# A change to a kernel

A Trainium2 kernel in raw Bass. Each change is traced through the code before it is run; then its result is given, and at the end why.

## The inputs

From the reference program:

~~~python
kernel_name = 'mk_conv_seq_d4_conv_nchw256_r2_b2a622'
~~~

The reference program's inputs, by name, type and shape:

~~~text
x: float32 [4, 128, 32, 32]
L0_conv_Wq: float32 [32, 128]
L0_conv_Wk: float32 [32, 128]
L0_conv_Wv: float32 [32, 128]
L0_conv_Wp: float32 [128, 32]
L1_conv_w1: float32 [32, 128]
L1_conv_bn1_g: float32 [32]
L1_conv_bn1_b: float32 [32]
L1_conv_bn1_m: float32 [32]
L1_conv_bn1_v: float32 [32]
L1_conv_woff: float32 [27, 32, 3, 3]
L1_conv_boff: float32 [27]
L1_conv_w2: float32 [32, 32, 3, 3]
L1_conv_dcn_b: float32 [32]
L1_conv_bn2_g: float32 [32]
L1_conv_bn2_b: float32 [32]
L1_conv_bn2_m: float32 [32]
L1_conv_bn2_v: float32 [32]
L1_conv_w3: float32 [128, 32]
L1_conv_bn3_g: float32 [128]
L1_conv_bn3_b: float32 [128]
L1_conv_bn3_m: float32 [128]
L1_conv_bn3_v: float32 [128]
L2_conv_wq: float32 [16, 128]
L2_conv_bq: float32 [16]
L2_conv_wk: float32 [16, 128]
L2_conv_bk: float32 [16]
L2_conv_wv: float32 [128, 128]
L2_conv_bv: float32 [128]
L2_conv_gamma: float32 [1, 128, 1, 1]
L3_conv_gn_w: float32 [128]
L3_conv_gn_b: float32 [128]
L3_conv_Wq: float32 [128, 128]
L3_conv_bq: float32 [128]
L3_conv_Wk: float32 [128, 128]
L3_conv_bk: float32 [128]
L3_conv_Wv: float32 [128, 128]
L3_conv_bv: float32 [128]
L3_conv_Wp: float32 [128, 128]
L3_conv_bp: float32 [128]
~~~

## The kernel

This version passes the check below. Parts that the changes do not touch are left out, as marked.

~~~python
import numpy as np
import concourse.bass as bass
from concourse import mybir
from contextlib import ExitStack
BATCH, C, H, W = 4, 128, 32, 32
N = H * W
P = 128
TILES = N // P
ROWS = P // W
HALF = 512
R = 32
QK2 = C // 8
TAPS = 9
CORNERS = 4
GROUP = C // 32
EPS = 1e-5
CELLS = H + 1
TABLE = CELLS * CELLS
TCHUNKS = -(-TABLE // P)
TLAST = TABLE - (TCHUNKS - 1) * P
YX = 2 * TAPS
OFFS = 3 * TAPS
TAPS_A_TURN = 3
TURNS = TAPS // TAPS_A_TURN
TR = TAPS_A_TURN * R
ROUND = 1.5 * 2 ** 23
PIECES = ((TCHUNKS - 1,), range(0, 4), range(4, 8))
PLACES = ((0, 0), (0, 1), (1, 0), (1, 1))
COLUMNS = [
    ("ident", P), ("wq0", P), ("wk0", P), ("wv0", R), ("wp0", P), ("ones", 1),
    ("ones0", R), ("dsum", 1),
    ("w1", P), ("bn_g", 3), ("bn_b", 3), ("bn_m", 3), ("bn_v", 3), ("dcn_b", 1),
    ("woff", 4 * R), ("boff", 1), ("osum", OFFS), ("base", TILES * YX), ("w2", TURNS * P), ("w3", P),
# ... lines 34 to 41 left out
WIDTH = _at
FIRST = AT["w1"][0]
def build(nc, x_dram, weights_dram, out_dram):
    fp32, fp32r, bf16, int32 = mybir.dt.float32, mybir.dt.float32r, mybir.dt.bfloat16, mybir.dt.int32
    ALU, ACT, X = mybir.AluOpType, mybir.ActivationFunctionType, mybir.AxisListType.X
# ... lines 47 to 49 left out
    with ctx:
        def sb(name, shape, dt=fp32):
            return ctx.enter_context(nc.sbuf_tensor(name, shape, dt))
        def sem(name):
            return ctx.enter_context(nc.semaphore(name))
        tables = [nc.dram_tensor(f"cell_table{n}", (TABLE, CORNERS * R), fp32).ap() for n in range(2)]
        wts = sb("wts", [P, WIDTH])
        def wt(name, rows=P):
            a, b = AT[name]
            return wts[0:rows, a:b]
        ident = wt("ident")
        xall = sb("xall", [P, BATCH, N])
        xcur = x2 = sb("xcur_x2", [P, N])
# ... lines 63 to 91 left out
        rows_all = sb("rows_all", [P, BATCH, TILES * TAPS], int32)
        rows_cur = sb("rows_cur", [P, 2, TILES * TAPS], int32)
        corner_w = sb("corner_w", [P, BATCH, TILES, TAPS * CORNERS])
        got = sb("got", [P, TILES, TAPS, CORNERS * R])
        weighed = sb("weighed", [P, TAPS, CORNERS * R])
        samples = sb("samples", [P, 2, TAPS * R])
        samplesT = sb("samplesT", [TR, TURNS, N])
        stats = sb("stats", [P, 2, 6])
        mom = sb("mom", [P, 2])
# ... lines 101 to 103 left out
        gstd = sb("gstd", [P, 1])
        table_load = sb("table_load", [P, 1])
        gscale = sb("gscale", [P, 1])
        gbias = sb("gbias", [P, 1])
# ... lines 108 to 120 left out
        def pb(name, width):
            return ctx.enter_context(nc.psum_tensor(name, [P, width], fp32))
# ... lines 123 to 176 left out
        w2_mm = sem("w2_mm")
        h2_high = sem("h2_high")
        h2_split = sem("h2_split")
        w3_mm = sem("w3_mm")
        x2_added = sem("x2_added")
        x2_copied = sem("x2_copied")
        mom_ready = sem("mom_ready")
        g_mm = sem("g_mm")
        gvar_ready = sem("gvar_ready")
        gstd_ready = sem("gstd_ready")
        gaff_ready = sem("gaff_ready")
        h3_ready = sem("h3_ready")
        q3_mm = sem("q3_mm")
        q3_ready = sem("q3_ready")
        k3_mm = sem("k3_mm")
        k3_ready = sem("k3_ready")
        v3_mm = sem("v3_mm")
        v3_ready = sem("v3_ready")
        s3_mm = sem("s3_mm")
        max3_done = sem("max3_done")
        exp3_done = sem("exp3_done")
        inv3_done = sem("inv3_done")
        pt_mm = sem("pt_mm")
        pt_dve = sem("pt_dve")
        pt_act = sem("pt_act")
        o3_mm = sem("o3_mm")
        o3_norm = sem("o3_norm")
        ot3_mm = sem("ot3_mm")
        y_ready = sem("y_ready")
        y_out = sem("y_out")
        block = ctx.enter_context(nc.Block())
        def halves(bank):
            return [(bank[:, h * HALF:(h + 1) * HALF], slice(h * HALF, (h + 1) * HALF)) for h in range(2)]
        def quarter(c, n=1):
            return slice(c * R, (c + n) * R)
        @block.sync
        def _(sp):
            sp.dma_start(wts[:, 0:FIRST], weights_dram[:, 0:FIRST]).then_inc(weights0_in, 16)
            for b in range(1, BATCH):
                sp.dma_start(xall[:, b, :], x_view[b]).then_inc(x_in[b], 16)
            tab_pair = tabS[:, :, :, :].rearrange("p (a n) k d -> p a n k d", n=2)
            with sp.Fori(0, BATCH // 2) as i:
                for n, table in enumerate(tables):
                    sp.wait_ge(tab_copied, 6 * i + 3 * n + 3)
                    sp.sem_inc(sp_go, 1)
                    sp.wait_ge(table_free, 2 * i + n + 1)
                    sp.sem_inc(sp_go, 1)
                    sp.dma_start(table[0:(TCHUNKS - 1) * P, :].rearrange("(k p) d -> p k d", p=P),
                                 tab_pair[:, bass.ds(i, 1), n, 0:TCHUNKS - 1, :].rearrange("p a k d -> p (a k) d"))\
                        .then_inc(tab_out[n], 16)
                    sp.dma_start(table[(TCHUNKS - 1) * P:TABLE, :],
                                 tab_pair[0:TLAST, bass.ds(i, 1), n, TCHUNKS - 1, :].rearrange("p a d -> p (a d)"))\
                        .then_inc(tab_out[n], 16)
            with sp.Fori(0, BATCH - 1) as i:
                sp.wait_ge(y_ready, i + 2)
                sp.sem_inc(sp_go, 1)
                sp.dma_start(out_view[bass.ds(i, 1), :, :].rearrange("b c n -> (b c) n"), y[:, :]).then_inc(y_out, 16)
            for h in range(2):
                at = slice(h * HALF, (h + 1) * HALF)
                sp.wait_ge(y_ready, BATCH + 1 + h)
                sp.dma_start(out_view[BATCH - 1, :, at], y[:, at]).then_inc(y_out, 16)
            sp.wait_ge(y_out, 16 + 16 * (BATCH + 1))
            for n in range(2):
                sp.wait_ge(tab_out[n], 16 * BATCH)
        @block.gpsimd
        def _(pool):
            rows_pair = rows_all[:, :, :].rearrange("p (a n) k -> p a n k", n=2)
            with pool.Fori(0, BATCH // 2) as i:
                for n, table in enumerate(tables):
                    pool.wait_ge(rows_ready, 2 * i + n + 1)
                    nc.gpsimd.tensor_copy(rows_cur[:, n, :], rows_pair[:, bass.ds(i, 1), n, :].rearrange("p a k -> p (a k)"))\
                        .then_inc(rows_copied, 1)
                    pool.wait_ge(rows_copied, 2 * i + n + 1)
                    pool.wait_ge(tab_out[n], 32 * i + 32)
                    for t in range(TILES):
                        pool.wait_ge(slot_free, 2 * TILES * i + TILES * n + t + 1)
                        pool.sem_inc(pool_go, 1)
                        for k in range(TAPS):
                            at = t * TAPS + k
                            nc.gpsimd.indirect_dma_start(
                                got[:, t, k, :], None, table,
                                bass.IndirectOffsetOnAxis(ap=rows_cur[:, n, at:at + 1], axis=0)).then_inc(got_sem[t], 16)
        @block.tensor
        def _(pe):
            def project(to, w, x, done):
                for bank, at in halves(to):
                    last = nc.tensor.matmul(bank, w, x[:, at], start=True, stop=True)
                last.then_inc(done, 1)
            def scores(L, i, t, bank):
                for to, at in halves(bank):
                    last = nc.tensor.matmul(to, q_stack[0:3 * R, t * P:(t + 1) * P], k_stack[0:3 * R, at],
                                            start=True, stop=True)
                last.then_inc(s_mm[L], 1)
            def shift_rows(L, i, bank):
                pe.wait_ge(shift_ready[L], i + 1)
                for t in range(TILES):
                    last = nc.tensor.matmul(bank[3 * R:4 * R, t * P:(t + 1) * P], shift[:, t, :], ident16[:, :],
                                            start=True, stop=True)
                last.then_inc(shift_mm[L], 1)
            def shifted_scores(L, i, j, bank):
                for to, at in halves(bank):
                    last = nc.tensor.matmul(to, k_stack[:, j * P:(j + 1) * P], q_stack[:, at], start=True, stop=True)
                last.then_inc(t_mm[L], 1)
            def weigh_values(L, t, to, width):
                for j in range(TILES):
                    last = nc.tensor.matmul(to, expT[:, j, t * P:(t + 1) * P], vT[:, j, C - width:C + 1],
                                            start=j == 0, stop=j == TILES - 1)
                last.then_inc(o_mm[L], 1)
            def l0_project(i):
                pe.wait_ge(x_ready[0], i + 1)
                project(xq, wt("wq0"), xcur, q_mm[0])
                project(yy, wt("wk0"), xcur, k_mm[0])
            def l0_values_in(i, h):
                for j in range(h * TILES // 2, (h + 1) * TILES // 2):
                    last = nc.tensor.matmul(xo[:, j * R:(j + 1) * R], xcur[:, j * P:(j + 1) * P], wt("wv0"),
                                            start=True, stop=True)
                if h:
                    last.then_inc(v_mm[0], 1)
            def l0_scores(i, t):
                if t == 0:
                    pe.wait_ge(q_ready[0], i + 1)
                    pe.wait_ge(k_ready[0], i + 1)
                if t >= 2:
                    pe.wait_ge(max_done[0], TILES * i + t - 1)
                scores(0, i, t, (xs, ys)[t % 2])
            def l0_shift(i):
                pe.wait_ge(max_done[0], TILES * i + TILES - 1)
                shift_rows(0, i, xs)
            def l0_shifted(i, j):
                if j == 0:
                    pe.wait_ge(shift_done[0], i + 1)
                    pe.wait_ge(max_done[0], TILES * i + TILES)
                if j >= 2:
                    pe.wait_ge(exp_done[0], TILES * i + j - 1)
                shifted_scores(0, i, j, (ys, xs)[j % 2])
            def l0_parts(to, g, v):
                for bank, at in halves(to):
                    for c in range(4):
                        j = g * 4 + c
                        last = nc.tensor.matmul(bank[quarter(c), :], v(j), expT[:, j, at],
                                                start=g == 0, stop=g == TILES // 4 - 1)
                return last
            def l0_denominators(i, g, pair):
                pe.wait_ge(exp_done[0], TILES * i + (TILES if g else TILES - 1 if pair is ys else TILES // 2))
                last = l0_parts(pair, g, lambda j: wt("ones0"))
                if g:
                    last.then_inc(d4_mm, 1)
            def l0_values(i):
                l0_parts(xs, 0, lambda j: vT[:, j, C - R:C])
                l0_parts(xs, 1, lambda j: vT[:, j, C - R:C]).then_inc(o_mm[0], 1)
            def l0_end(i, samples_too):
                pe.wait_ge(d4_copied, i + 1)
                for t in range(TILES):
                    last = nc.tensor.matmul(ys[:, t:t + 1], d4[:, t * P:(t + 1) * P], wt("dsum"), start=True, stop=True)
                last.then_inc(d_mm, 1)
                pe.wait_ge(o4_copied, i + 1)
                project(xs, wt("wp0"), o4, wp_mm)
                if samples_too:
                    l1_turn(0, 2, xo)
                pe.wait_ge(inv0_done, i + 1)
                for t in range(TILES):
                    last = nc.tensor.matmul(ys[:, t * P:(t + 1) * P], inv[:, t:t + 1].to_broadcast([P, P]), ident,
                                            start=True, stop=True)
                last.then_inc(inv0_mm, 1)
                if samples_too:
                    l1_turn(0, 3, xo)
            def l1_conv1(i, h, bank, pieces=(0, 1)):
                for piece in pieces:
                    at = piece * HALF // 2
                    last = nc.tensor.matmul(bank[:, at:at + HALF // 2], wt("w1"),
                                            xall[:, bass.ds(i, 1), h * HALF + at:h * HALF + at + HALF // 2]
                                            .rearrange("p b n -> p (b n)"), start=True, stop=True)
                if 1 in pieces:
                    last.then_inc(conv1_mm, 1)
            def l1_offsets(i, h):
                pe.wait_ge(cells_done, 2 * CORNERS * i + 2 * CORNERS)
                for n, (a, b) in enumerate(PLACES):
                    last = nc.tensor.matmul((yt, yo)[h][quarter(n), :], wt("woff")[:, quarter(n)],
                                            cells[:, h * H // 2 + a:(h + 1) * H // 2 + a, b:b + W],
                                            start=True, stop=True)
                last.then_inc(off4_mm, 1)
            def l1_offsets_turn(i, part, bank):
                if part == 0:
                    pe.wait_ge(off4_copied, 2 * i + 2)
                for t in range(2 * part, 2 * part + 2):
                    last = nc.tensor.matmul(bank[:, t * OFFS:(t + 1) * OFFS], offs4[:, t * P:(t + 1) * P], wt("osum"),
                                            start=True, stop=True)
                if part == 3:
                    last.then_inc(off_mm, 1)
            def l1_table(i, n, bank):
                flat = cells[:, :, :].rearrange("p a b -> p (a b)")
                for k in PIECES[n]:
                    rows = P if k < TCHUNKS - 1 else TLAST
                    last = nc.tensor.transpose(bank[0:rows, k % 4 * P:(k % 4 + 1) * P],
                                               flat[:, k * P:k * P + rows], ident)
                last.then_inc(tab_mm, 1)
            def l1_turn(i, t, bank):
                pe.wait_ge(sample_ready, TILES * i + t + 1)
                if t:
                    pe.wait_ge(st_copied, TILES * i + t)
                for g in range(TURNS):
                    last = nc.tensor.transpose(bank[0:TR, g * P:(g + 1) * P], samples[:, t % 2, g * TR:(g + 1) * TR], ident)
                last.then_inc(st_mm, 1)
            def l1_conv2(i, h):
                pe.wait_ge(st_copied, TILES * i + (TILES // 2) * (h + 1))
                bank, at = halves(ys)[h]
                for g in range(TURNS):
                    last = nc.tensor.matmul(bank, wt("w2", TR)[:, g * P:(g + 1) * P], samplesT[:, g, at],
                                            start=g == 0, stop=g == TURNS - 1)
                if h:
                    last.then_inc(w2_mm, 1)
            def l1_conv3(i):
                pe.wait_ge(h2_split, i + 1)
                project(ys, w3_stack[:, :], h2_stack, w3_mm)
            def l2_q(i):
                pe.wait_ge(x_ready[2], i + 1)
                project(ys, wt("wq2"), x2, q_mm[2])
            def l2_k(i):
                project(xq, wt("wk2"), x2, k_mm[2])
            def l2_v(i):
                for j in range(TILES):
                    last = nc.tensor.matmul(xs[:, j * C:(j + 1) * C], x2[:, j * P:(j + 1) * P], wt("wv2"),
                                            start=True, stop=True)
                last.then_inc(v_mm[2], 1)
            def l2_scores(i, t):
                if t == 0:
                    pe.wait_ge(q_ready[2], i + 1)
                    pe.wait_ge(k_ready[2], i + 1)
                if t >= 2:
                    pe.wait_ge(max_done[2], TILES * i + t - 1)
                scores(2, i, t, (xq, xs)[t % 2])
            def l2_shifted(i, j):
                if j == 0:
                    pe.wait_ge(shift_done[2], i + 1)
                if j >= 2:
                    pe.wait_ge(exp_done[2], TILES * i + j - 1)
                shifted_scores(2, i, j, (xs, xq)[j % 2])
            def l2_values(i, t):
                if t == 0:
                    pe.wait_ge(exp_done[2], TILES * i + TILES)
                if t >= 2:
                    pe.wait_ge(o_norm, (TILES - 1) * i + t - 1)
                weigh_values(2, t, (xo, xp)[t % 2][:, 0:C + 1], C)
            def l2_end(i, h):
                for t in range(h * TILES // 2, (h + 1) * TILES // 2):
                    if t < TILES - 1:
                        pe.wait_ge(o_norm, (TILES - 1) * i + t + 1)
                    else:
                        pe.wait_ge(o_last, i + 1)
                    last = nc.tensor.transpose(xs[:, t * P:(t + 1) * P], oT[:, t, :], ident)
                last.then_inc(ot_mm, 1)
            def l3_groups(i):
                pe.wait_ge(mom_ready, i + 1)
                nc.tensor.matmul(yo[:, 0:2], wt("gavg"), mom[:, :], start=True, stop=True).then_inc(g_mm, 1)
            def l3_project(i):
                pe.wait_ge(h3_ready, 2 * i + 1)
                project(yy, wt("wq3"), h3, q3_mm)
            def l3_k(i):
                project(ys, wt("wk3"), h3, k3_mm)
            def l3_values_in(i, h):
                if h == 0:
                    pe.wait_ge(q3_ready, i + 1)
                for j in range(h * TILES // 2, (h + 1) * TILES // 2):
                    last = nc.tensor.matmul(yy[:, j * C:(j + 1) * C], h3[:, j * P:(j + 1) * P], u3[:, :],
                                            start=True, stop=True)
                if h:
                    last.then_inc(v3_mm, 1)
            def l3_scores(i, t, pair):
                if t == 0:
                    pe.wait_ge(k3_ready, i + 1)
                for to, at in halves(pair):
                    last = nc.tensor.matmul(to, q3[:, t * P:(t + 1) * P], k3[:, at], start=True, stop=True)
                last.then_inc(s3_mm, 1)
            def l3_turn(i, t, h, bank):
                if h and bank is yt:
                    pe.wait_ge(pt_dve, TILES * i + t + 1)
                elif not h:
                    pe.wait_ge(exp3_done, TILES * i + t + 1)
                    if t == 0:
                        pe.wait_ge(v3_ready, i + 1)
                for j in range(TILES // 2):
                    at = (h * TILES // 2 + j) * P
                    last = nc.tensor.transpose(bank[:, j * P:(j + 1) * P], probs[:, t % 2, at:at + P], ident)
                last.then_inc(pt_mm, 1)
            def l3_values(i, t):
                pe.wait_ge(pt_act, TILES * i + t + 1)
                pe.wait_ge(pt_dve, TILES * i + t + 1)
                if t:
                    pe.wait_ge(o3_norm, TILES * i + t)
                for j in range(TILES):
                    last = nc.tensor.matmul(yo[:, 0:C], probsT[:, j * P:(j + 1) * P], v3T[:, j, :],
                                            start=j == 0, stop=j == TILES - 1)
                last.then_inc(o3_mm, 1)
            def l3_end(i, first, end):
                pe.wait_ge(o3_norm, TILES * i + end)
                for t in range(first, end):
                    last = nc.tensor.transpose(ys[:, t * P:(t + 1) * P], o3T[:, t, :], ident)
                last.then_inc(ot3_mm, 1)
            def first_loop_step(a, b, following, samples_too=False):
                if b is not None:
                    pe.wait_ge(x1_ready, b + 1)
                    pe.wait_ge(q_ready[0], a + 1)
                    l1_conv1(b, 0, xp)
                for t in range(TILES):
                    l0_scores(a, t)
                    if t in (4, 5):
                        l0_values_in(a, t - 4)
                    if b is not None and t in (1, 2):
                        l1_conv1(b, 1, yo, (t - 1,))
                    if b is not None and t == 6:
                        l1_offsets(b, 0)
                if b is not None:
                    l1_offsets(b, 1)
                l0_shift(a)
                if b is not None:
                    l1_offsets_turn(b, 0, xp)
                    l1_offsets_turn(b, 1, xp)
                    l1_offsets_turn(b, 2, xp)
                for j in range(TILES):
                    l0_shifted(a, j)
                    if b is not None and j == 1:
                        l1_offsets_turn(b, 3, xp)
                    if b is not None and j == 4:
                        pe.wait_ge(v_ready[0], a + 1)
                        l1_table(b, 0, xo)
                    if b is not None and j in (5, 6):
                        l1_table(b, j - 4, (yt, yo)[j - 5])
                pe.wait_ge(v_ready[0], a + 1)
                if b is not None:
                    pe.wait_ge(off_read, b + 1)
                    pe.wait_ge(tab_copied, 3 * b + 1)
                for g in range(2):
                    l0_denominators(a, g, ys if samples_too else xq)
                if samples_too:
                    l1_turn(0, 0, xo)
                l0_values(a)
                if samples_too:
                    l1_turn(0, 1, xo)
                l0_end(a, samples_too)
                if b is not None:
                    pe.wait_ge(tab_copied, 3 * b + 3)
                if following is not None:
                    l0_project(following)
            def second_loop_step(a, b, c):
                L3, L2, SAMPLES = a is not None, b is not None, c is not None
                turn_banks = (yt, yt) if L2 else (yt, xp)
                if L2:
# ... lines 524 to 625 left out
            pe.wait_ge(weights0_in, 16)
            l0_project(0)
            first_loop_step(0, None, 1)
            pe.wait_ge(weights_in, 16)
# ... lines 630 to 634 left out
            l1_conv1(BATCH - 1, 0, yt)
            nc.tensor.matmul(ys[:, 0:C], wt("wvT3"), wt("wp3"), start=True, stop=True)
            nc.tensor.matmul(ys[:, C:2 * C], wt("bv3"), wt("wp3"), start=True, stop=True).then_inc(setup_pe, 1)
            l1_turn(0, 5, xo)
            l1_conv1(BATCH - 1, 1, yo)
# ... lines 640 to 655 left out
        def _(act):
            def copy(to, bank):
                return nc.scalar.activation(to, bank, ACT.Copy)
            def exponentials(L, i, j, bank):
                act.wait_ge(t_mm[L], TILES * i + j + 1)
                nc.scalar.activation(expT[:, j, :], bank[:, :], ACT.Exp).then_inc(exp_done[L], 1)
            def shift_copy(L, i, bank):
                act.wait_ge(shift_mm[L], i + 1)
                copy(q_stack[quarter(3), :], bank[quarter(3), :]).then_inc(shift_done[L], 1)
            def l0_project(i):
                act.wait_ge(q_mm[0], i + 1)
                nc.scalar.activation(q_stack[0:3 * R, :], xq[0:3 * R, :], ACT.Copy, scale=float(R) ** -0.5)\
                    .then_inc(q_high[0], 1)
                act.wait_ge(k_mm[0], i + 1)
                copy(k_stack[0:3 * R, :], yy[0:3 * R, :]).then_inc(k_high[0], 1)
            def l0_values_in(i):
                act.wait_ge(v_mm[0], i + 1)
                copy(vT[:, :, C - R:C], xo[:, 0:TILES * R].rearrange("p (j r) -> p j r", r=R)).then_inc(v_ready[0], 1)
            def l0_end(i):
                act.wait_ge(o_mm[0], i + 1)
                copy(o4, xs[:, :]).then_inc(o4_copied, 1)
            def l0_projected(i):
                act.wait_ge(wp_mm, i + 1)
                copy(x1_part, xs[:, :]).then_inc(wp_copied, 1)
            def l0_next(i):
                copy(xcur[:, :], xall[:, bass.ds(i, 1), :].rearrange("p b n -> p (b n)")).then_inc(x_ready[0], 1)
            def l1_cells(i, h, bank):
                act.wait_ge(conv1_mm, 2 * i + h + 1)
                for c in range(CORNERS):
                    dy, dx = c // 2, c % 2
                    at = slice(1 - dy + h * H // 2, 1 - dy + (h + 1) * H // 2)
                    nc.scalar.activation(cells[quarter(c), at, 1 - dx:1 - dx + W],
                                         bank[quarter(c), :].rearrange("p (a b) -> p a b", b=W), ACT.Relu,
                                         bias=bn_t[quarter(c), 0:1], scale=bn_s[quarter(c), 0:1]).then_inc(cells_done, 1)
            def l1_offsets(i, h):
                act.wait_ge(off4_mm, 2 * i + h + 1)
                nc.scalar.activation(offs4[:, h * HALF:(h + 1) * HALF], (yt, yo)[h][:, :], ACT.Identity,
                                     bias=wt("boff")).then_inc(off4_copied, 1)
            def l1_mask(i):
                act.wait_ge(off_read, i + 1)
                nc.scalar.activation(mexp[:, :, :], offs[:, :, YX:OFFS], ACT.Exp, scale=-1.0).then_inc(mask_exp, 1)
            def l1_table(i, n, bank):
                act.wait_ge(tab_mm, 3 * i + n + 1)
                first, chunks = PIECES[n][0], len(PIECES[n])
                rows = P if first < TCHUNKS - 1 else TLAST
                to = tabS[0:rows, bass.ds(i, 1), first:first + chunks, :].rearrange("p i k d -> p (i k) d")
                copy(to, bank[0:rows, 0:chunks * P].rearrange("p (k d) -> p k d", d=P)).then_inc(tab_copied, 1)
            def l1_turn(i, t, bank):
                act.wait_ge(st_mm, TILES * i + t + 1)
                copy(samplesT[:, :, t * P:(t + 1) * P],
                     bank[0:TR, 0:TURNS * P].rearrange("p (g n) -> p g n", g=TURNS)).then_inc(st_copied, 1)
            def l1_conv2(i):
                act.wait_ge(w2_mm, i + 1)
                for to in (h2_full, h2_stack):
                    nc.scalar.activation(to[:, :], ys[:, :], ACT.Relu, bias=bn_t[:, 1:2], scale=bn_s[:, 1:2])\
                        .then_inc(h2_high, 1)
            def l1_end(i):
                act.wait_ge(x2_added, i + 1)
                nc.scalar.activation(x2[:, :], x2_sum[:, :], ACT.Relu, bias=bn_t[:, 2:3]).then_inc(x_ready[2], 1)
            def l1_keep(i):
                copy(xall[:, bass.ds(i, 1), :].rearrange("p b n -> p (b n)"), x2[:, :]).then_inc(x2_copied, 1)
            def l2_q(i):
                act.wait_ge(q_mm[2], i + 1)
                nc.scalar.activation(q_stack[0:3 * R, :], ys[0:3 * R, :], ACT.Identity, bias=wt("bq2")[0:3 * R, :])\
                    .then_inc(q_high[2], 1)
            def l2_k(i):
                act.wait_ge(k_mm[2], i + 1)
                nc.scalar.activation(k_stack[0:3 * R, :], xq[0:3 * R, :], ACT.Identity, bias=wt("bk2")[0:3 * R, :])\
                    .then_inc(k_high[2], 1)
            def l2_values(i, t):
                act.wait_ge(inv2_done, TILES * i + t + 1)
                nc.scalar.activation(oT[:, t, :], (xo, xp)[t % 2][:, 0:C], ACT.Copy, scale=inv[:, t:t + 1])\
                    .then_inc(o_norm, 1)
            def l3_deviation(i):
                act.wait_ge(gvar_ready, i + 1)
                nc.scalar.activation(gstd[:, :], gvar[:, :], ACT.Sqrt).then_inc(gstd_ready, 1)
            def l3_norm(i):
                act.wait_ge(gaff_ready, i + 1)
                nc.scalar.activation(h3[:, :], x3[:, :], ACT.Identity, bias=gbias[:, :], scale=gscale[:, :])\
                    .then_inc(h3_ready, 1)
            def l3_residual(i):
                act.wait_ge(y_out, 16 * i + 16)
                nc.scalar.activation(x3s[:, :], x3[:, :], ACT.Identity, bias=bp3s[:, :], scale=2.0 ** -0.5)\
                    .then_inc(h3_ready, 1)
            def l3_q(i):
                act.wait_ge(q3_mm, i + 1)
                nc.scalar.activation(q3[:, :], yy[:, :], ACT.Identity, bias=bq3s[:, :], scale=float(C) ** -0.5)\
                    .then_inc(q3_ready, 1)
            def l3_k(i):
                act.wait_ge(k3_mm, i + 1)
                nc.scalar.activation(k3[:, :], ys[:, :], ACT.Identity, bias=wt("bk3")).then_inc(k3_ready, 1)
            def l3_exp(i, t, pair):
                act.wait_ge(max3_done, TILES * i + t + 1)
                if t >= 2:
                    act.wait_ge(pt_mm, 2 * TILES * i + 2 * (t - 1))
                nc.scalar.activation(probs[:, t % 2, :], pair[:, :], ACT.Exp, bias=neg_max3[:, t:t + 1],
                                     accum_out=denom3[:, t:t + 1]).then_inc(exp3_done, 1)
            def l3_turn(i, t, bank):
                act.wait_ge(pt_mm, 2 * TILES * i + 2 * t + 2)
                copy(probsT[:, HALF:N], bank[:, :]).then_inc(pt_act, 1)
            def l3_values(i, t):
                act.wait_ge(o3_mm, TILES * i + t + 1)
                act.wait_ge(inv3_done, TILES * i + t + 1)
                nc.scalar.activation(o3T[:, t, :], yo[:, 0:C], ACT.Copy, scale=inv3[:, t:t + 1]).then_inc(o3_norm, 1)
            def first_loop_step(a, b, following, samples_too=False):
                if b is not None:
                    l1_cells(b, 0, xp)
                    l1_cells(b, 1, yo)
                l0_values_in(a)
                if b is not None:
                    for h in range(2):
                        l1_offsets(b, h)
                shift_copy(0, a, xs)
                for j in range(TILES):
                    exponentials(0, a, j, (ys, xs)[j % 2])
                    if b is not None and j == 5:
                        l1_mask(b)
                        l1_table(b, 0, xo)
                if b is not None:
                    l1_table(b, 1, yt)
                    l1_table(b, 2, yo)
                if samples_too:
                    l1_turn(0, 0, xo)
                if following is not None:
                    l0_next(following)
                l0_end(a)
                if samples_too:
                    l1_turn(0, 1, xo)
                l0_projected(a)
                if samples_too:
                    l1_turn(0, 2, xo)
                    l1_turn(0, 3, xo)
                if following is not None:
                    l0_project(following)
            def second_loop_step(a, b, c):
                L3, L2, SAMPLES = a is not None, b is not None, c is not None
                if L3:
                    nc.scalar.activation(table_load[:, :], wt("ones0")[:, 0:1], ACT.Sqrt)
                if L2:
                    l2_q(b)
                if L3:
                    l3_deviation(a)
                    l3_norm(a)
                if L2:
                    l2_k(b)
                if L3:
                    l3_q(a)
                    l3_k(a)
                if L2:
                    l1_keep(b)
                if L3:
                    l3_residual(a)
                    l3_exp(a, 0, ys)
                if SAMPLES and not L3:
                    l1_turn(c, 0, yo)
                    l1_turn(c, 1, yo)
                start = 4 if L3 else 2
                for t in range(TILES):
                    if L3 and t:
                        l3_values(a, t - 1)
                    if L2 and not L3 and t == 2:
                        for piece, bank in enumerate((ys, yt, yo)):
                            l1_table(BATCH - 1, piece, bank)
                    if L2 and t == 3:
                        shift_copy(2, b, xq)
                    if SAMPLES and t > 3:
                        l1_turn(c, t - start, yo)
                    if L3:
                        l3_turn(a, t, yt if L2 else xp)
                    if L2 and 3 <= t < 7:
                        exponentials(2, b, 2 * t - 6, xs)
                    if L3 and t + 1 < TILES:
                        l3_exp(a, t + 1, (ys if L2 else (ys, xs)[(t + 1) % 2]))
                    if L2 and 3 <= t < 7:
                        exponentials(2, b, 2 * t - 5, xq)
                if L2:
                    l2_values(b, 0)
                    l2_values(b, 1)
                if L3:
                    l3_values(a, TILES - 1)
                if SAMPLES:
                    l1_turn(c, TILES - start, yt)
                if L3 and SAMPLES:
                    l1_turn(c, 5, yt)
                if L2:
                    for n in range(2, TILES - 1):
                        l2_values(b, n)
                        if SAMPLES and L3 and n == 4:
                            l1_turn(c, 6, yt)
                            l1_turn(c, 7, yt)
                            l1_conv2(c)
                        if SAMPLES and not L3 and n == 3:
                            l1_turn(c, 7, yt)
                        if SAMPLES and not L3 and n == 4:
                            l1_conv2(c)
                if SAMPLES:
                    l1_end(c)
            act.dma_start(xall[:, 0, :], x_view[0]).then_inc(x_in[0], 16)
            act.dma_start(wts[:, FIRST:WIDTH], weights_dram[:, FIRST:WIDTH]).then_inc(weights_in, 16)
            act.wait_ge(weights0_in, 16)
            l0_project(0)
            act.wait_ge(x_in[1], 16)
            first_loop_step(0, None, 1)
            act.wait_ge(setup_dve, 1)
            nc.scalar.activation(bn_std[:, :], bn_std[:, :], ACT.Sqrt).then_inc(setup_sqrt, 1)
            act.wait_ge(setup_dve, 2)
            for b in range(2, BATCH):
                act.wait_ge(x_in[b], 16)
            with act.Fori(0, BATCH - 2) as i:
                first_loop_step(i + 1, i, i + 2)
            first_loop_step(BATCH - 1, BATCH - 2, None, samples_too=True)
            l1_turn(0, 4, xo)
            l1_cells(BATCH - 1, 0, yt)
            act.wait_ge(setup_pe, 1)
            for n, to in enumerate((u3, bvp3)):
                copy(to[:, :], ys[:, n * C:(n + 1) * C]).then_inc(setup_act, 1)
            l1_turn(0, 5, xo)
            l1_turn(0, 6, xo)
            l1_cells(BATCH - 1, 1, yo)
            l1_turn(0, 7, xo)
            l1_conv2(0)
            for h in range(2):
                l1_offsets(BATCH - 1, h)
            l1_end(0)
            l1_mask(BATCH - 1)
            second_loop_step(None, 0, 1)
            with act.Fori(0, BATCH - 2) as i:
                second_loop_step(i, i + 1, i + 2)
            second_loop_step(BATCH - 2, BATCH - 1, None)
            second_loop_step(BATCH - 1, None, None)
        @block.vector
        def _(dve):
            def low_part(stack, c, bank, n, before, high, done, op=ALU.add):
                dve.wait_ge(high, n)
                nc.vector.scalar_tensor_tensor(stack[quarter(c), :], bank[quarter(c), :], before,
                                               stack[quarter(c), :].bitcast(fp32), op, ALU.subtract).then_inc(done, 1)
            def maximum(L, i, t, bank):
                dve.wait_ge(s_mm[L], TILES * i + t + 1)
                nc.vector.tensor_reduce(neg_max[:, t:t + 1], bank[:, :], axis=X, op=ALU.max,
                                        negate=True).then_inc(max_done[L], 1)
            def shift_parts(L, i):
                dve.drain()
                nc.vector.tensor_copy(shift[:, :, 0:1], neg_max[:, :].rearrange("p (t a) -> p t a", a=1))
                dve.drain()
                nc.vector.tensor_tensor(shift[:, :, 1:2], neg_max[:, :].rearrange("p (t a) -> p t a", a=1),
                                        shift[:, :, 0:1], ALU.subtract).then_inc(shift_ready[L], 1)
            def l0_project(i):
                low_part(q_stack, 2, xq, i + 1, float(R) ** -0.5, q_high[0], q_ready[0], ALU.mult)
                low_part(k_stack, 1, yy, i + 1, 0.0, k_high[0], k_ready[0])
            def l0_denominators(i, samples_too):
                if samples_too:
                    l1_samples(0, 0)
                dve.wait_ge(d4_mm, i + 1)
                nc.vector.tensor_copy(d4, (ys if samples_too else xq)[:, :]).then_inc(d4_copied, 1)
                if samples_too:
                    l1_samples(0, 1)
                    l1_samples(0, 2)
                dve.wait_ge(d_mm, i + 1)
                nc.vector.reciprocal(inv[:, :], ys[:, 0:TILES]).then_inc(inv0_done, 1)
                if samples_too:
                    l1_samples(0, 3)
            def l0_end(i):
                dve.wait_ge(inv0_mm, i + 1)
                dve.wait_ge(wp_copied, i + 1)
                nc.vector.tensor_tensor(x1_part, ys[:, :], x1_part, ALU.mult)
                dve.drain()
                x = xall[:, bass.ds(i, 1), :].rearrange("p b n -> p (b n)")
                nc.vector.tensor_tensor(x, x1_part, x, ALU.add).then_inc(x1_ready, 1)
            def l1_coordinates(i, bank):
                dve.wait_ge(off_mm, i + 1)
                nc.vector.tensor_copy(offs[:, :, :], bank[:, 0:TILES * OFFS].rearrange("p (t k) -> p t k", k=OFFS))\
# ... lines 927 to 936 left out
                dve.drain()
                nc.vector.scalar_tensor_tensor(rows_all[:, bass.ds(i, 1), :].rearrange("p b (t k) -> p (b t) k", k=TAPS),
                                               low[:, :, 0:TAPS], float(CELLS), low[:, :, TAPS:YX],
                                               ALU.mult, ALU.add).then_inc(rows_ready, 1)
# ... lines 941 to 951 left out
                for c in range(CORNERS):
                    part = (rest, frac)[c % 2]
                    to = corner_w[:, bass.ds(i, 1), :, :].rearrange("p b t (k c) -> p (b t k) c", c=CORNERS)[:, :, c]
                    last = nc.vector.tensor_tensor(to.rearrange("p (t k) -> p t k", k=TAPS), wy[:, c // 2, :, :],
                                                   part[:, :, TAPS:YX], ALU.mult)
                last.then_inc(corner_ready, 1)
            def l1_weigh(i, t):
                dve.wait_ge(got_sem[t], 16 * TAPS * (i + 1))
                w = corner_w[:, bass.ds(i, 1), t, :].rearrange("p b k -> p (b k)")
                nc.vector.tensor_tensor(weighed[:, :, :].rearrange("p k (c r) -> p (k c) r", r=R),
                                        got[:, t, :, :].rearrange("p k (c r) -> p (k c) r", r=R),
                                        w.rearrange("p (k a) -> p k a", a=1).to_broadcast([P, TAPS * CORNERS, R]),
                                        ALU.mult).then_inc(slot_free, 1)
                dve.drain()
                if t == TILES - 1:
                    dve.sem_inc(table_free, 1)
            def l1_add(i, t, early=False):
                if t >= 2 or early:
                    dve.wait_ge(st_mm, TILES * i + t - 1)
                nc.vector.tensor_reduce(samples[:, t % 2, :].rearrange("p (k r) -> p k r", r=R),
                                        weighed[:, :, :].rearrange("p k (c r) -> p k r c", r=R),
                                        axis=X, op=ALU.add).then_inc(sample_ready, 1)
                dve.drain()
            def l1_samples(i, t, early=False):
                l1_weigh(i, t)
                l1_add(i, t, early)
            def l1_conv2(i):
                dve.wait_ge(h2_high, 2 * i + 2)
                nc.vector.tensor_tensor(h2_stack[quarter(2, 2), :], h2_full[quarter(2, 2), :],
                                        h2_stack[quarter(2, 2), :].bitcast(fp32), ALU.subtract).then_inc(h2_split, 1)
            def l1_end(i):
                dve.wait_ge(w3_mm, i + 1)
                nc.vector.scalar_tensor_tensor(x2_sum[:, :], ys[:, :], bn_s[:, 2:3],
                                               xall[:, bass.ds(i, 1), :].rearrange("p b n -> p (b n)"),
                                               ALU.mult, ALU.add).then_inc(x2_added, 1)
            def l2_v(i):
                dve.wait_ge(v_mm[2], i + 1)
                nc.vector.tensor_tensor(vT[:, :, 0:C], xs[:, :].rearrange("p (j c) -> p j c", c=C),
                                        wt("bv2").rearrange("p (a c) -> p a c", a=1).to_broadcast([P, TILES, C]),
                                        ALU.add).then_inc(v_ready[2], 1)
            def l2_values(i, t):
                dve.wait_ge(o_mm[2], TILES * i + t + 1)
                bank = (xo, xp)[t % 2]
                nc.vector.reciprocal(inv[:, t:t + 1], bank[:, C:C + 1]).then_inc(inv2_done, 1)
                if t == TILES - 1:
                    dve.drain()
                    nc.vector.tensor_scalar(oT[:, t, :], bank[:, 0:C], inv[:, t:t + 1], None, ALU.mult)\
                        .then_inc(o_last, 1)
            def l2_end(i, h):
                dve.wait_ge(ot_mm, 2 * i + h + 1)
                if h == 0:
                    dve.wait_ge(x2_copied, i + 1)
                at = slice(h * HALF, (h + 1) * HALF)
                nc.vector.scalar_tensor_tensor(x3[:, at], xs[:, at], wt("gamma"),
                                               xall[:, bass.ds(i, 1), at].rearrange("p b n -> p (b n)"), ALU.mult,
                                               ALU.add)
            def l2_statistics(h):
                dve.drain()
                nc.vector.bn_stats(stats[:, h, :], x3[:, h * HALF:(h + 1) * HALF])
            def l3_moments(i):
                dve.drain()
                nc.vector.bn_aggr(mom[:, :], stats[:, :, :].rearrange("p h s -> p (h s)"))
                dve.drain()
                nc.vector.scalar_tensor_tensor(mom[:, 1:2], mom[:, 0:1], mom[:, 0:1], mom[:, 1:2], ALU.mult,
                                               ALU.add).then_inc(mom_ready, 1)
# ... lines 1017 to 1031 left out
            def l3_values_in(i):
                dve.wait_ge(v3_mm, i + 1)
                nc.vector.tensor_tensor(v3T[:, :, :], yy[:, :].rearrange("p (j c) -> p j c", c=C),
                                        bvp3[:, :].rearrange("p (a c) -> p a c", a=1).to_broadcast([P, TILES, C]),
                                        ALU.add).then_inc(v3_ready, 1)
            def l3_max(i, t, pair):
                dve.wait_ge(s3_mm, TILES * i + t + 1)
                nc.vector.tensor_reduce(neg_max3[:, t:t + 1], pair[:, :], axis=X, op=ALU.max,
                                        negate=True).then_inc(max3_done, 1)
            def l3_turn(i, t):
                dve.wait_ge(pt_mm, 2 * TILES * i + 2 * t + 1)
                nc.vector.tensor_copy(probsT[:, 0:HALF], yt[:, :]).then_inc(pt_dve, 1)
            def l3_inverse(i, t):
                dve.wait_ge(exp3_done, TILES * i + t + 1)
                nc.vector.reciprocal(inv3[:, t:t + 1], denom3[:, t:t + 1]).then_inc(inv3_done, 1)
            def l3_end(i, h=None):
                dve.wait_ge(ot3_mm, i + 1 + (h or 0))
                dve.wait_ge(h3_ready, 2 * i + 2)
                at = slice(0, N) if h is None else slice(h * HALF, (h + 1) * HALF)
                nc.vector.scalar_tensor_tensor(y[:, at], ys[:, at], 2.0 ** -0.5, x3s[:, at], ALU.mult,
                                               ALU.add).then_inc(y_ready, 1)
            def first_loop_step(a, b, following, samples_too=False):
                for t in range(TILES):
                    maximum(0, a, t, (xs, ys)[t % 2])
                shift_parts(0, a)
                if b is not None:
                    l1_coordinates(b, xp)
                l0_denominators(a, samples_too)
                l0_end(a)
                if following is not None:
                    l0_project(following)
            def second_loop_step(a, b, c):
                L3, L2, SAMPLES = a is not None, b is not None, c is not None
                if L3:
                    l3_moments(a)
# ... lines 1067 to 1135 left out
            dve.wait_ge(weights0_in, 16)
            nc.vector.tensor_copy(ident16[:, :], ident)
            nc.vector.tensor_copy(k_stack[quarter(3), :], wt("ones")[quarter(3), :].to_broadcast([R, N]))
            dve.wait_ge(x_in[0], 16)
            nc.vector.tensor_copy(xcur[:, :], xall[:, 0, :]).then_inc(x_ready[0], 1)
            l0_project(0)
            first_loop_step(0, None, 1)
            dve.wait_ge(weights_in, 16)
# ... lines 1144 to 1180 left out
def pack(a):
    w = np.zeros((P, WIDTH), np.float32)
    def put(name, value):
        value = np.asarray(value, np.float32)
        value = value.reshape(value.shape[0], -1)
        w[:value.shape[0], AT[name][0]:AT[name][1]] = value
    def column(v):
        return np.asarray(v).reshape(-1, 1)
    four = lambda v: np.concatenate([v] * 4, axis=0)
    put("ident", np.eye(P))
    put("wq0", four(a["L0_conv_Wq"]).T)
    put("wk0", four(a["L0_conv_Wk"]).T)
    put("wv0", a["L0_conv_Wv"].T)
    put("wp0", four(a["L0_conv_Wp"].T))
    put("ones", (np.arange(P) // 2 == 3 * R // 2)[:, None])
    put("ones0", np.ones((P, R)))
    put("dsum", (np.arange(P) % R == 0)[:, None])
    put("w1", four(a["L1_conv_w1"]).T)
# ... lines 1199 to 1216 left out
    w2 = a["L1_conv_w2"].reshape(R, R, TURNS, TAPS_A_TURN).transpose(3, 1, 2, 0)
    put("w2", np.concatenate([w2] * 4, axis=3).reshape(TR, TURNS * P))
    put("w3", four(a["L1_conv_w3"].T))
    pad = lambda v: four(np.concatenate([v, np.zeros((R - QK2,) + v.shape[1:], np.float32)], axis=0))
# ... lines 1221 to 1238 left out
def kernel(**inputs):
# ... lines 1240 to 1245 left out
    x_ap = nc.dram_tensor("x_dram", x.shape, fp32, kind="ExternalInput").ap()
    w_ap = nc.dram_tensor("weights_dram", w.shape, fp32, kind="ExternalInput").ap()
    o_ap = nc.dram_tensor("out_dram", x.shape, fp32, kind="ExternalOutput").ap()
# ... lines 1249 to 1252 left out
~~~

## The check

Each version is built for the chip and then run in the instruction-level simulator with its race detector on. The run must end, and the outputs must be finite and agree with the reference within bounds. A version can fail by a data race, a semaphore race, a deadlock, NaN or inf, wrong values, a read of memory that it has not written, or a refusal by the build. The simulator fills memory that was never written with NaN and refuses most reads of bytes that still belong to an earlier tile.

## Change 1, to the kernel above

~~~diff
--- before.py
+++ after.py
@@ -759,6 +759,9 @@
                 nc.scalar.activation(o3T[:, t, :], yo[:, 0:C], ACT.Copy, scale=inv3[:, t:t + 1]).then_inc(o3_norm, 1)
             def first_loop_step(a, b, following, samples_too=False):
                 if b is not None:
+                    nc.scalar.activation(table_load[:, :], wt("ones0")[:, 0:1], ACT.Exp)
+                l0_project(a)
+                if b is not None:
                     l1_cells(b, 0, xp)
                     l1_cells(b, 1, yo)
                 l0_values_in(a)
@@ -785,8 +788,6 @@
                 if samples_too:
                     l1_turn(0, 2, xo)
                     l1_turn(0, 3, xo)
-                if following is not None:
-                    l0_project(following)
             def second_loop_step(a, b, c):
                 L3, L2, SAMPLES = a is not None, b is not None, c is not None
                 if L3:
@@ -853,7 +854,6 @@
             act.dma_start(xall[:, 0, :], x_view[0]).then_inc(x_in[0], 16)
             act.dma_start(wts[:, FIRST:WIDTH], weights_dram[:, FIRST:WIDTH]).then_inc(weights_in, 16)
             act.wait_ge(weights0_in, 16)
-            l0_project(0)
             act.wait_ge(x_in[1], 16)
             first_loop_step(0, None, 1)
             act.wait_ge(setup_dve, 1)
~~~

### Trace

1. Hunks, all in the ScalarE block.
- Hunk 1: `first_loop_step` gains, when `b is not None`, an Exp of `wt("ones0")[:, 0:1]` into `table_load`, with no wait and no increment. `l0_project(a)` follows it and touches `xq`, `yy`, `q_stack`, `k_stack`, `q_mm[0]`, `k_mm[0]`, `q_high[0]`, `k_high[0]`.
- Hunk 2: `l0_project(following)` is removed from the end of the step.
- Hunk 3: `l0_project(0)` before `act.wait_ge(x_in[1], 16)` is removed.

2. Counts. ScalarE steps run with a = 0 (prologue), a = 1 and 2 (`Fori(0, 2)`, a = i + 1), and a = 3 (tail). Before, projections were called for 0, then following = 1, 2, 3. Now they are called for a = 0, 1, 2, 3. The wait values `q_mm[0] >= i + 1` are again 1, 2, 3, 4, and `q_high[0]` and `k_high[0]` each end at 4. The removed calls take their two waits with them to the new place; none is lost.

3. Projection 0 now stands behind `act.wait_ge(x_in[1], 16)`. Can that DMA depend on ScalarE? SP issues `xall[:, b, :]` for b = 1..3 straight after the first weights, with no wait, so the increment arrives regardless.

4. Projection 1 now stands behind the setup block: `act.wait_ge(setup_dve, 1)`, the Sqrt that increments `setup_sqrt`, `act.wait_ge(setup_dve, 2)`, and the `x_in[2]`, `x_in[3]` waits. Does VectorE need projection 1 before it raises `setup_dve`? VectorE's order is `l0_project(0)`, `first_loop_step(0, None, 1)`, `dve.wait_ge(weights_in, 16)`, then lines left out. Its step ends with `if following is not None: l0_project(following)`, here following = 1. That calls `low_part(q_stack, 2, xq, i + 1, ..., q_high[0], ...)`, whose first line is `dve.wait_ge(high, n)` with n = 2.

5. Values at that point. `q_high[0]` is incremented only in ScalarE's `l0_project`. Projection 0 brings it to 1. The second increment used to come at the end of ScalarE's `first_loop_step(0, None, 1)`, ahead of `act.wait_ge(setup_dve, 1)`. It now comes in `first_loop_step(1, 0, 2)`, the first trip of the loop, after both `setup_dve` waits. VectorE therefore stands at `q_high[0] >= 2` with the value 1, and ScalarE stands at `setup_dve >= 1`.

6. Where is `setup_dve` raised? The increment is in lines left out. What is printed: VectorE's code from `dve.wait_ge(weights0_in, 16)` through `first_loop_step(0, None, 1)` carries no `setup_dve` increment. With b = None it runs `maximum`, `shift_parts`, `l0_denominators`, `l0_end`, `l0_project`, all printed. Could another engine raise it? The SP and GpSimd blocks are printed whole and do not name it. TensorE's printed code up to `pe.wait_ge(weights_in, 16)` does not either, and matmuls reach only PSUM, while `bn_std` is what ScalarE's Sqrt reads in place right after the wait. The columns `bn_g`, `bn_v` lie after `FIRST = AT["w1"][0]`, so they arrive with `weights_in`, which VectorE waits on only after its blocked step. Every VectorE instruction that can prepare `bn_std` thus stands behind `q_high[0] >= 2`. The cycle is closed: ScalarE waits for VectorE's setup, and VectorE waits for ScalarE's projection 1.

7. Does anything fail before the stall? In step a = 0 the Exp is skipped because b is None, and ScalarE's instruction order up to `l0_projected(0)` is as before, with only the `x_in[1]` wait moved ahead. TensorE finishes its step, passes `x_ready[0] >= 2` from `l0_next(1)`, writes `xq` and `yy`, and raises `q_mm[0]` and `k_mm[0]` to 2. Its next step holds `pe.wait_ge(q_ready[0], a + 1)` = 2, which VectorE never raises. SP stops at `tab_copied >= 3`, GpSimd at `rows_ready >= 1`. No new access executes before these stops.

8. Remaining places. The Exp operand is a [128, 1] fp32 SBUF column in `ones0`, before `FIRST`, covered by `act.wait_ge(weights0_in, 16)`; it is legal for ScalarE. `table_load` is written on trips a = 1, 2, 3 and later by the Sqrt in `second_loop_step`, with no semaphore of its own; no printed line reads it. Whether the detector would object to those repeated writes never comes to a test, since they lie behind the stall. For a = 2 and 3 nothing with a wait stands between the old and new place of the projection, only the loop edge and the Exp.

9. Weighing. The cycle of steps 4 to 6 does not depend on timing and is met at the end of the prologue step, before any `table_load` write. The run is expected to stop with ScalarE at `setup_dve >= 1` and VectorE at `q_high[0] >= 2`: a deadlock.

Verdict before the run: it deadlocks (chance of passing: 3 in 100).

### Result

The version deadlocked.

~~~text
DeadlockException: Deadlock detected!
simulate(): machine quiescent with 12 timeline(s) still parked — deadlock:
  Core 0: DVE waits for ACT, ACT waits for DVE.
  The program has branches, so an instruction said to be still to come may never run.
  Core 0: DVE is stuck at I-3353 (TensorScalarPtr, kernel.py:890): q_high_0 (Sem114) is 1 and must be >= 2. ACT I-2635 (Activation, kernel.py:667) would add 1, but comes 8 instructions after I-2622, where ACT is stuck; 1 more instruction would add to it.
  Core 0: ACT is stuck at I-2622 (Activation, kernel.py:860): setup_dve (Sem106) is 0 and must be >= 1. DVE I-3357 (TensorScalarPtr, kernel.py:1144) would add 1, but comes 2 instructions after I-3353, where DVE is stuck; 1 more instruction would add to it.
  Core 0: PL is stuck at I-4306 (FusedRegOps, just before kernel.py:247): rows_ready (Sem164) is
~~~

## Trying a fix

Steps 4 to 6 found it: DVE holds at `q_high_0` 1 of 2, ACT at `setup_dve` 0 of 1. Projection 1's two halves must lie on one side of setup; moving VectorE's half to its step's start also keeps ScalarE's new order. The message is cut at PL.

~~~diff
--- before.py
+++ after.py
@@ -1052,4 +1052,5 @@
                                                ALU.add).then_inc(y_ready, 1)
             def first_loop_step(a, b, following, samples_too=False):
+                l0_project(a)
                 for t in range(TILES):
                     maximum(0, a, t, (xs, ys)[t % 2])
@@ -1059,6 +1060,4 @@
                 l0_denominators(a, samples_too)
                 l0_end(a)
-                if following is not None:
-                    l0_project(following)
             def second_loop_step(a, b, c):
                 L3, L2, SAMPLES = a is not None, b is not None, c is not None
@@ -1139,5 +1138,4 @@
             dve.wait_ge(x_in[0], 16)
             nc.vector.tensor_copy(xcur[:, :], xall[:, 0, :]).then_inc(x_ready[0], 1)
-            l0_project(0)
             first_loop_step(0, None, 1)
             dve.wait_ge(weights_in, 16)
~~~

VectorE now reaches its setup without `q_high[0] >= 2`, so ScalarE passes `setup_dve` and then projects. Each index 0 to 3 is still projected once if the left-out VectorE loop calls the step for a = 1, 2, 3, as is likely. VectorE's setup loses its order after projection 1, which matters only if a left-out line shares `xq`, `yy` or the stacks. The `table_load` writes are now tested. Chance of passing: 88 in 100.

The patched version passed the check.

The run confirms that the cycle is gone and the `table_load` writes pass; it was not run on a chip. The patch cures the fault and keeps the change, giving up projection 1's low parts ahead of VectorE's setup. "must lie on one side of setup" is false: ScalarE's half before setup and VectorE's after it also breaks the cycle. "matters only if" is too narrow: `xcur`, which TensorE's projection reads, counts too. The left-out VectorE loop calls were guessed.

## Why change 1 failed

The rule comes from the code: each engine runs its waits in program order, so two engines that each wait for an increment standing behind the other's wait never move.

Before the change, `if following is not None: l0_project(following)` at the end of ScalarE's prologue step gave VectorE its increment ahead of the `setup_dve` wait.

A chip would hang as well (not run): the Trainium skill, "Debugging Trainium Hangs", lists an unsatisfiable set of semaphore waits as a cause of hangs.

The trace in hindsight. The forecast of a deadlock was right, and steps 4 and 5 decided it. Step 6 rested on left-out lines for the place of the `setup_dve` increment; the message settles it, placing that increment after VectorE's stuck instruction. The message also confirms step 7's GpSimd stop on `rows_ready`; the stops given for TensorE and SP are not in the printed part. Step 8's doubt over the repeated `table_load` writes is answered for the check: the patched version keeps the Exp and passed.

To carry over. When a producing call moves from the end of one step to the head of the next, list every wait that now stands ahead of it, one-time setup between the prologue step and the loop included. Check whether the engine that raises those semaphores first waits, directly or through another engine, for the moved call's increment.
